# A change to a kernel

A Trainium2 kernel in Tile for eight cores. Each change is traced through the code before it is run; then its result is given, and at the end why.

## The inputs

From the reference program:

~~~python
kernel_name = 'mk_xattn_seq_d1_seqx_r2_a74199'
~~~

The reference program's inputs, by name, type and shape, before any split over the cores:

~~~text
x: bfloat16 [2, 2048, 640]
ctx_2048: bfloat16 [2, 77, 1024]
fside_Bx4x4_0: bfloat16 [2, 4, 4]
L0_xattn_w_q: bfloat16 [640, 640]
L0_xattn_w_k: bfloat16 [1024, 640]
L0_xattn_w_v: bfloat16 [1024, 640]
L0_xattn_w_k_ip: bfloat16 [1024, 640]
L0_xattn_w_v_ip: bfloat16 [1024, 640]
L0_xattn_w_out: bfloat16 [640, 640]
L0_xattn_b_out: bfloat16 [640]
~~~

## The kernel

This version passes the check below.

~~~python
import numpy as np
from concourse import mybir, bass
from concourse.libnrt import get_dma_mask_from_physical
import concourse.libnrt as libnrt
BF = mybir.dt.bfloat16
F32 = mybir.dt.float32
ALU = mybir.AluOpType
ACTF = mybir.ActivationFunctionType
AX = mybir.AxisListType.X
def input_shard_spec():
    heads = (None, ("core_b", "hbm"))
    return {
        "x": ("core_a", ("core_b", "hbm"), None),
        "ctx_2048": ("core_a", None, None),
        "fside_Bx4x4_0": ("core_a", None, None),
        "L0_xattn_w_k": heads,
        "L0_xattn_w_v": heads,
        "L0_xattn_w_k_ip": heads,
        "L0_xattn_w_v_ip": heads,
    }
def phys(logical, arm):
    return libnrt.logical_to_physical_core_id(logical, arm.pa.node_id, trn_type="TRN2")
def popcount(v):
    return bin(v).count("1")
def correction_weights():
    w = np.zeros((128, 5, 77), np.float32)
    for i in range(4):
        for g in range(5):
            w[32 * i + g, g, 0:69] = -1.0
            w[32 * i + 5 + g, g, 69:77] = -1.0
            for base, value in ((10, -9984.0), (15, -16.0)):
                for m in range(4):
                    w[32 * i + base + m, g, 73 + m] = value
                w[32 * i + base + 4, g, 69:73] = value
    return w
def kernel(tc, ins, outs):
    nc = tc.nc
    bf_np = mybir.dt.np(BF)
    x, out = ins["x"], outs[0]
    ctx, bbox = ins["ctx_2048"], ins["fside_Bx4x4_0"]
    wk, wv = ins["L0_xattn_w_k"], ins["L0_xattn_w_v"]
    wki, wvi = ins["L0_xattn_w_k_ip"], ins["L0_xattn_w_v_ip"]
    wq, wout, bout = ins["L0_xattn_w_q"], ins["L0_xattn_w_out"], ins["L0_xattn_b_out"]
    ov = out.rearrange("b (q c p) d -> p c (b q) d", q=4, c=4, p=128)
    POOL, SP = mybir.EngineType.Pool, mybir.EngineType.SP
    ident_d = nc.inline_tensor(np.eye(128, dtype=np.float32).astype(bf_np), name="ident_d")
    cw_d = nc.inline_tensor(correction_weights().astype(bf_np), name="cw_d")
    rows = np.arange(128)
    pos = np.zeros((4, 128, 8), np.float32)
    pos[:, :, 0] = ((rows % 64).astype(np.float32) / np.float32(63))[None]
    for q in range(4):
        for c in range(4):
            pos[q, :, 1 + c] = (8 * q + 2 * c + rows // 64).astype(np.float32) / np.float32(31)
    pos[:, 0:69, 5] = 1.0
    pos[:, 69:77, 6] = 1.0
    pos_d = nc.inline_tensor(pos, name="pos_d")
    with tc.sbuf_pool(name="sb", bufs=1) as sb, tc.psum_pool(name="psS", bufs=1) as psS, \
            tc.psum_pool(name="psW", bufs=4) as psW, tc.sbuf_pool(name="wk", bufs=2) as work:
        pid = nc.sync.partition_id()
        xs = sb.tile([128, 4, 640], BF, name="xs")
        wqs = sb.tile([128, 5, 640], BF, name="wqs")
        wos = sb.tile([128, 5, 640], BF, name="wos")
        ctxs = sb.tile([77, 1024], BF, name="ctxs")
        wkv = sb.tile([128, 4, 8, 160], BF, name="wkv")
        ident = sb.tile([128, 128], BF, name="ident")
        cw = sb.tile([128, 5, 77], BF, name="cw")
        posn = sb.tile([128, 8], F32, name="posn")
        bb = sb.tile([128, 16], BF, name="bb")
        bb32 = sb.tile([128, 4, 4], F32, name="bb32")
        brow = sb.tile([128, 640], BF, name="brow")
        nc.sync.dma_start(out=ctxs[:], in_=ctx[0])
        nc.scalar.dma_start(out=ident[:], in_=ident_d[:, :])
        for n, w in enumerate((wki, wk, wvi, wv)):
            eng = nc.sync if n % 2 else nc.scalar
            eng.dma_start(out=wkv[:, n], in_=w.rearrange("(p j) n -> p j n", j=8))
        nc.sync.dma_start(out=xs[:], in_=x[0].rearrange("(c p) d -> p c d", p=128))
        nc.scalar.dma_start(out=wqs[:], in_=wq.rearrange("(k p) n -> p k n", p=128))
        nc.sync.dma_start(out=cw[:], in_=cw_d[:, :, :])
        nc.sync.dma_start(out=posn[:], in_=pos_d[bass.ds(pid % 4, 1), :, :].rearrange("o p c -> p (o c)"))
        nc.scalar.dma_start(out=bb[:], in_=bbox.rearrange("o m k -> o (m k)").broadcast_to([128, 16]))
        nc.scalar.dma_start(out=brow[:], in_=bout[None, :].broadcast_to([128, 640]))
        nc.sync.dma_start(out=wos[:], in_=wout.rearrange("(g p) n -> p g n", p=128))
        ctxT = sb.tile([128, 8, 77], BF, name="ctxT")
        ctxI = sb.tile([128, 8, 77], BF, name="ctxI")
        nc.gpsimd.memset(ctxI[:], 0.0)
        cv = ctxs[:].rearrange("t (p j) -> t j p", j=8)
        for j0 in (0, 4):
            tp = psW.tile([128, 4, 128], BF, name="tp", tag="w")
            for j in range(4):
                nc.tensor.transpose(tp[:, j, 0:77], cv[:, j0 + j, :], ident[0:77, 0:77])
            nc.vector.tensor_copy(ctxT[:, j0:j0 + 4, :], tp[:, :, 0:77])
            nc.scalar.copy(ctxI[:, j0:j0 + 4, 69:77], tp[:, :, 69:77])
        kv = psW.tile([128, 2, 160], F32, name="kv", tag="w")
        kvp = psW.tile([128, 2, 160], F32, name="kvp", tag="w")
        for s, o in ((0, kv), (2, kvp)):
            for j in range(8):
                nc.tensor.matmul(o[0:77, 0, :], lhsT=ctxI[:, j, :], rhs=wkv[:, s, j, :], start=j == 0, stop=False)
            for j in range(8):
                nc.tensor.matmul(o[0:69, 0, :], lhsT=ctxT[:, j, 0:69], rhs=wkv[:, s + 1, j, :], start=False, stop=j == 7)
        kown = sb.tile([77, 160], BF, name="kown")
        vown = sb.tile([77, 2, 160], BF, name="vown")
        nc.scalar.activation(kown[:], kv[0:77, 0, :], ACTF.Copy, scale=float(32 ** -0.5))
        nc.vector.tensor_scalar(out=vown[:, 0, :], in0=kvp[0:77, 0, :], scalar1=posn[0:77, 5:6], scalar2=None, op0=ALU.mult)
        nc.vector.tensor_scalar(out=vown[:, 1, :], in0=kvp[0:77, 0, :], scalar1=posn[0:77, 6:7], scalar2=None, op0=ALU.mult)
        kt_ps = psW.tile([32, 5, 128], BF, name="kt_ps", tag="w")
        for g in range(5):
            nc.tensor.transpose(kt_ps[:, g, 0:77], kown[:, 32 * g:32 * g + 32], ident[0:77, 0:77])
        ktown = sb.tile([32, 5, 77], BF, name="ktown")
        nc.vector.tensor_copy(ktown[:], kt_ps[:, :, 0:77])
        kT = sb.tile([128, 5, 77], BF, name="kT")
        vt = sb.tile([77, 640], BF, name="vt")
        vi = sb.tile([77, 640], BF, name="vi")
        alls = [sb.tile([128, 8, 640], BF, name=f"all{c}") for c in range(4)]
        ress = [sb.tile([128, 640], BF, name=f"res{c}") for c in range(4)]
        with tc.collective(replica_groups=[list(range(8))],
                           shared_outs=[kT[:], vt[:], vi[:]] + [a[:] for a in alls], sems=5) as cc:
            for arm in tc.SwitchCoreId(engines=[POOL], n=256):
                r = arm.logical % 8
                base, q = arm.logical - r, r % 4
                me = phys(arm.logical, arm)
                transfers = []
                for t in range(4):
                    p = phys(base + r - q + t, arm)
                    mask = 0x000f << (4 * t)
                    def to(ap):
                        return [bass.Dst(ap, rid=arm.pa.rid, pnc=p % 8, write_sem=cc.sems[4].sem)]
                    kp = []
                    for j in range(5):
                        g, i = divmod(5 * q + j, 4)
                        kp.append(([bass.Src(ktown[:, j, :])], to(kT[32 * i:32 * i + 32, g, :])))
                    transfers.append(bass.RemoteDMATransfer(dma_engine_mask=mask, pieces=kp + [
                        ([bass.Src(vown[:, 0, :])], to(vt[:, 160 * q:160 * q + 160])),
                        ([bass.Src(vown[:, 1, :])], to(vi[:, 160 * q:160 * q + 160])),
                    ]))
                cc.remote_dma_fused(transfers)
            cc.wait_inc(cc.sems[4], 16, acquire=[kT[:], vt[:], vi[:]])
            xT = sb.tile([128, 5, 512], BF, name="xT")
            for k in range(5):
                tp = psW.tile([128, 4, 128], BF, name="tpx", tag="w")
                for c in range(4):
                    nc.tensor.transpose(tp[:, c, :], xs[:, c, 128 * k:128 * k + 128], ident[:])
                (nc.vector.tensor_copy if k % 2 else nc.scalar.copy)(xT[:, k, :], tp[:].rearrange("p c r -> p (c r)"))
            qT = sb.tile([128, 5, 512], BF, name="qT")
            for g in range(5):
                qp = psW.tile([128, 512], F32, name="qp", tag="w")
                for k in range(5):
                    nc.tensor.matmul(qp[:], lhsT=wqs[:, k, 128 * g:128 * g + 128], rhs=xT[:, k, :], start=k == 0, stop=k == 4)
                (nc.scalar.copy if g % 2 else nc.vector.tensor_copy)(qT[:, g, :], qp[:])
            nc.gpsimd.tensor_copy(bb32[:].rearrange("p m k -> p (m k)"), bb[:])
            inx = sb.tile([128, 2, 4], F32, name="inx")
            iny = sb.tile([128, 2, 4, 4], F32, name="iny")
            ins_ = sb.tile([128, 4, 4], F32, name="ins_")
            mk = sb.tile([128, 4, 5], F32, name="mk")
            nc.vector.tensor_scalar(out=inx[:, 0], in0=bb32[:, :, 0], scalar1=posn[:, 0:1], scalar2=None, op0=ALU.is_le)
            nc.vector.tensor_scalar(out=inx[:, 1], in0=bb32[:, :, 2], scalar1=posn[:, 0:1], scalar2=None, op0=ALU.is_ge)
            nc.vector.tensor_tensor(out=inx[:, 0], in0=inx[:, 0], in1=inx[:, 1], op=ALU.mult)
            yv = posn[:, 1:5][:, :, None].broadcast_to([128, 4, 4])
            nc.vector.tensor_tensor(out=iny[:, 0], in0=bb32[:, None, :, 1].broadcast_to([128, 4, 4]), in1=yv, op=ALU.is_le)
            nc.vector.tensor_tensor(out=iny[:, 1], in0=bb32[:, None, :, 3].broadcast_to([128, 4, 4]), in1=yv, op=ALU.is_ge)
            nc.vector.tensor_tensor(out=iny[:, 0], in0=iny[:, 0], in1=iny[:, 1], op=ALU.mult)
            nc.vector.tensor_tensor(out=ins_[:], in0=iny[:, 0], in1=inx[:, 0:1, :].broadcast_to([128, 4, 4]), op=ALU.mult)
            nc.vector.tensor_scalar(out=mk[:, :, 0:4], in0=ins_[:], scalar1=-1.0, scalar2=1.0, op0=ALU.mult, op1=ALU.add)
            nc.vector.tensor_reduce(out=mk[:, :, 4], in_=ins_[:], axis=AX, op=ALU.max)
            cm = sb.tile([128, 4, 4, 32], BF, name="cm")
            nc.gpsimd.memset(cm[:], 0.0)
            mk8 = sb.tile([128, 4, 8], F32, name="mk8")
            for lo in (10, 15):
                nc.vector.tensor_copy(cm[:, :, :, lo:lo + 5], mk[:][:, :, None, :].broadcast_to([128, 4, 4, 5]))
            nc.vector.tensor_scalar(out=mk8[:, :, 0:4], in0=mk[:, :, 4:5].broadcast_to([128, 4, 4]), scalar1=-10000.0, scalar2=None, op0=ALU.mult)
            nc.vector.tensor_scalar(out=mk8[:, :, 4:8], in0=mk[:, :, 0:4], scalar1=-10000.0, scalar2=None, op0=ALU.mult)
            xb = sb.tile([128, 4, 640], F32, name="xb")
            for c in range(4):
                nc.gpsimd.tensor_tensor(out=xb[:, c, :], in0=xs[:, c, :], in1=brow[:], op=ALU.add)
            onest = sb.tile([77, 2, 32], BF, name="onest")
            nc.vector.tensor_copy(onest[:, 0, :], posn[0:77, 5:6].broadcast_to([77, 32]))
            nc.vector.tensor_copy(onest[:, 1, :], posn[0:77, 6:7].broadcast_to([77, 32]))
            corr = sb.tile([128, 512], BF, name="corr")
            P = sb.tile([77, 2, 5, 4, 256], BF, name="P")
            oT = sb.tile([128, 5, 512], BF, name="oT")
            for h in range(2):
                for c in (2 * h, 2 * h + 1):
                    sm = psS.tile([128, 4, 512], F32, name="sm", tag="s")
                    for g in range(5):
                        for i in range(4):
                            nc.tensor.matmul(sm[:, i, 77 * g:77 * g + 77], lhsT=qT[32 * i:32 * i + 32, g, 128 * c:128 * c + 128],
                                             rhs=kT[32 * i:32 * i + 32, g, :], start=True, stop=True, tile_position=(32 * i, 0))
                    smv = sm[:, :, 0:385].rearrange("p i (g t) -> p i g t", g=5)
                    nc.vector.tensor_reduce(out=cm[:, c, :, 0:5], in_=smv[:, :, :, 0:69], axis=AX, op=ALU.max)
                    mip = work.tile([128, 4, 5, 8], F32, name="mip")
                    for i in range(4):
                        nc.vector.tensor_tensor(out=mip[:, i], in0=smv[:, i, :, 69:77], in1=mk8[:, c:c + 1, :].broadcast_to([128, 5, 8]), op=ALU.add)
                    nc.vector.tensor_reduce(out=cm[:, c, :, 5:10], in_=mip[:], axis=AX, op=ALU.max)
                    tc_ps = psW.tile([128, 128], BF, name="tc_ps", tag="w")
                    nc.tensor.transpose(tc_ps[:], cm[:, c].rearrange("p i s -> p (i s)"), ident[:])
                    nc.vector.tensor_copy(corr[:, 128 * c:128 * c + 128], tc_ps[:])
                hs = slice(256 * h, 256 * h + 256)
                for g0 in (0, 2, 4):
                    ng = min(2, 5 - g0)
                    st = psS.tile([128, 4, 512], F32, name="st", tag="s")
                    for dg in range(ng):
                        g = g0 + dg
                        for i in range(4):
                            rs = slice(32 * i, 32 * i + 32)
                            o = st[0:77, i, 256 * dg:256 * dg + 256]
                            nc.tensor.matmul(o, lhsT=kT[rs, g, :], rhs=qT[rs, g, hs], start=True, stop=False, tile_position=(32 * i, 0))
                        for i in range(4):
                            rs = slice(32 * i, 32 * i + 32)
                            o = st[0:77, i, 256 * dg:256 * dg + 256]
                            nc.tensor.matmul(o, lhsT=cw[rs, g, :], rhs=corr[rs, hs], start=False, stop=True, tile_position=(32 * i, 0))
                    nc.scalar.activation(P[:, h, g0:g0 + ng].rearrange("p g i r -> p i g r"),
                                         st[0:77, :, 0:256 * ng].rearrange("p i (g r) -> p i g r", g=ng), ACTF.Exp)
                for g in range(5):
                    o2 = psW.tile([128, 2, 256], F32, name="o2", tag="w")
                    d2 = psW.tile([128, 2, 256], F32, name="d2", tag="w")
                    for t, v in ((0, vt), (1, vi)):
                        for i in range(4):
                            cs = slice(32 * i, 32 * i + 32)
                            hd = 4 * g + i
                            nc.tensor.matmul(o2[cs, t, :], lhsT=v[:, 32 * hd:32 * hd + 32], rhs=P[:, h, g, i, :],
                                             start=True, stop=True, tile_position=(0, 32 * i))
                        for i in range(4):
                            cs = slice(32 * i, 32 * i + 32)
                            nc.tensor.matmul(d2[cs, t, :], lhsT=onest[:, t, :], rhs=P[:, h, g, i, :],
                                             start=True, stop=True, tile_position=(0, 32 * i))
                    on = work.tile([128, 2, 256], BF, name="on")
                    ds = work.tile([128, 2, 256], F32, name="ds")
                    nc.vector.reciprocal(ds[:], d2[:])
                    nc.vector.tensor_tensor(out=on[:], in0=o2[:], in1=ds[:], op=ALU.mult)
                    nc.gpsimd.tensor_tensor(out=oT[:, g, hs], in0=on[:, 0, :], in1=on[:, 1, :], op=ALU.add)
                for c in (2 * h, 2 * h + 1):
                    for n0 in (0, 320):
                        op = psW.tile([128, 320], F32, name="op", tag="w")
                        for g in range(5):
                            nc.tensor.matmul(op[:], lhsT=oT[:, g, 128 * c:128 * c + 128], rhs=wos[:, g, n0:n0 + 320],
                                             start=g == 0, stop=g == 4)
                        nc.vector.tensor_tensor(out=ress[c][:, n0:n0 + 320], in0=op[:], in1=xb[:, c, n0:n0 + 320], op=ALU.add)
                    for arm in tc.SwitchCoreId(engines=[POOL, SP], n=256):
                        r = arm.logical % 8
                        base = arm.logical - r
                        p0 = phys(base, arm)
                        if r == 0:
                            nc.sync.dma_start(out=ov[:, c, 0, :], in_=ress[c][:])
                            tot = sum(popcount(get_dma_mask_from_physical(phys(base + s, arm), p0)) for s in range(1, 8))
                            cc.wait_inc(cc.sems[c], tot, acquire=[alls[c][:]])
                            nc.sync.dma_start(out=ov[:, c, 1:8, :], in_=alls[c][:, 1:8, :])
                        else:
                            cc.remote_dma(alls[c][:, r, :], ress[c][:], remote_sem=cc.sems[c], pid=p0 % 8,
                                          routing_id=arm.pa.rid,
                                          dma_engine_mask=get_dma_mask_from_physical(phys(arm.logical, arm), p0))
~~~

## The check

Each version is built for the chip and then run in the instruction-level simulator with its race detector on. The run must end, and the outputs must be finite and agree with the reference within bounds. A version can fail by a data race, a semaphore race, a deadlock, NaN or inf, wrong values, a read of memory that it has not written, or a refusal by the build. The simulator fills memory that was never written with NaN and refuses most reads of bytes that still belong to an earlier tile. Tile gives a tile its slot at its first write; tiles of one tag take their slots in the order in which the code first writes them, while other ready work may be reordered; a deadlock over slots is found when the kernel is built.

## Change 1, to the kernel above

~~~diff
--- before.py
+++ after.py
@@ -54,9 +54,9 @@
     pos[:, 0:69, 5] = 1.0
     pos[:, 69:77, 6] = 1.0
     pos_d = nc.inline_tensor(pos, name="pos_d")
+    PE, ACT, DVE = mybir.EngineType.PE, mybir.EngineType.Activation, mybir.EngineType.DVE
     with tc.sbuf_pool(name="sb", bufs=1) as sb, tc.psum_pool(name="psS", bufs=1) as psS, \
             tc.psum_pool(name="psW", bufs=4) as psW, tc.sbuf_pool(name="wk", bufs=2) as work:
-        pid = nc.sync.partition_id()
         xs = sb.tile([128, 4, 640], BF, name="xs")
         wqs = sb.tile([128, 5, 640], BF, name="wqs")
         wos = sb.tile([128, 5, 640], BF, name="wos")
@@ -68,89 +68,67 @@
         bb = sb.tile([128, 16], BF, name="bb")
         bb32 = sb.tile([128, 4, 4], F32, name="bb32")
         brow = sb.tile([128, 640], BF, name="brow")
+        nc.scalar.preload_act_table_set("natural_log_exp_and_others")
+        pid = nc.gpsimd.partition_id()
         nc.sync.dma_start(out=ctxs[:], in_=ctx[0])
         nc.scalar.dma_start(out=ident[:], in_=ident_d[:, :])
         for n, w in enumerate((wki, wk, wvi, wv)):
-            eng = nc.sync if n % 2 else nc.scalar
-            eng.dma_start(out=wkv[:, n], in_=w.rearrange("(p j) n -> p j n", j=8))
+            nc.scalar.dma_start(out=wkv[:, n], in_=w.rearrange("(p j) n -> p j n", j=8))
         nc.sync.dma_start(out=xs[:], in_=x[0].rearrange("(c p) d -> p c d", p=128))
-        nc.scalar.dma_start(out=wqs[:], in_=wq.rearrange("(k p) n -> p k n", p=128))
-        nc.sync.dma_start(out=cw[:], in_=cw_d[:, :, :])
-        nc.sync.dma_start(out=posn[:], in_=pos_d[bass.ds(pid % 4, 1), :, :].rearrange("o p c -> p (o c)"))
-        nc.scalar.dma_start(out=bb[:], in_=bbox.rearrange("o m k -> o (m k)").broadcast_to([128, 16]))
-        nc.scalar.dma_start(out=brow[:], in_=bout[None, :].broadcast_to([128, 640]))
+        nc.sync.dma_start(out=wqs[:], in_=wq.rearrange("(k p) n -> p k n", p=128))
         nc.sync.dma_start(out=wos[:], in_=wout.rearrange("(g p) n -> p g n", p=128))
+        nc.gpsimd.dma_start(out=posn[:], in_=pos_d[bass.ds(pid % 4, 1), :, :].rearrange("o p c -> p (o c)"))
+        nc.gpsimd.dma_start(out=bb[:], in_=bbox.rearrange("o m k -> o (m k)").broadcast_to([128, 16]))
+        nc.gpsimd.dma_start(out=cw[:], in_=cw_d[:, :, :])
+        nc.gpsimd.dma_start(out=brow[:], in_=bout[None, :].broadcast_to([128, 640]))
         ctxT = sb.tile([128, 8, 77], BF, name="ctxT")
         ctxI = sb.tile([128, 8, 77], BF, name="ctxI")
-        nc.gpsimd.memset(ctxI[:], 0.0)
-        cv = ctxs[:].rearrange("t (p j) -> t j p", j=8)
-        for j0 in (0, 4):
-            tp = psW.tile([128, 4, 128], BF, name="tp", tag="w")
-            for j in range(4):
-                nc.tensor.transpose(tp[:, j, 0:77], cv[:, j0 + j, :], ident[0:77, 0:77])
-            nc.vector.tensor_copy(ctxT[:, j0:j0 + 4, :], tp[:, :, 0:77])
-            nc.scalar.copy(ctxI[:, j0:j0 + 4, 69:77], tp[:, :, 69:77])
-        kv = psW.tile([128, 2, 160], F32, name="kv", tag="w")
-        kvp = psW.tile([128, 2, 160], F32, name="kvp", tag="w")
-        for s, o in ((0, kv), (2, kvp)):
-            for j in range(8):
-                nc.tensor.matmul(o[0:77, 0, :], lhsT=ctxI[:, j, :], rhs=wkv[:, s, j, :], start=j == 0, stop=False)
-            for j in range(8):
-                nc.tensor.matmul(o[0:69, 0, :], lhsT=ctxT[:, j, 0:69], rhs=wkv[:, s + 1, j, :], start=False, stop=j == 7)
         kown = sb.tile([77, 160], BF, name="kown")
         vown = sb.tile([77, 2, 160], BF, name="vown")
-        nc.scalar.activation(kown[:], kv[0:77, 0, :], ACTF.Copy, scale=float(32 ** -0.5))
-        nc.vector.tensor_scalar(out=vown[:, 0, :], in0=kvp[0:77, 0, :], scalar1=posn[0:77, 5:6], scalar2=None, op0=ALU.mult)
-        nc.vector.tensor_scalar(out=vown[:, 1, :], in0=kvp[0:77, 0, :], scalar1=posn[0:77, 6:7], scalar2=None, op0=ALU.mult)
-        kt_ps = psW.tile([32, 5, 128], BF, name="kt_ps", tag="w")
-        for g in range(5):
-            nc.tensor.transpose(kt_ps[:, g, 0:77], kown[:, 32 * g:32 * g + 32], ident[0:77, 0:77])
         ktown = sb.tile([32, 5, 77], BF, name="ktown")
-        nc.vector.tensor_copy(ktown[:], kt_ps[:, :, 0:77])
         kT = sb.tile([128, 5, 77], BF, name="kT")
         vt = sb.tile([77, 640], BF, name="vt")
         vi = sb.tile([77, 640], BF, name="vi")
+        xT = sb.tile([128, 5, 512], BF, name="xT")
+        qT = sb.tile([128, 5, 512], BF, name="qT")
+        inx = sb.tile([128, 2, 4], F32, name="inx")
+        iny = sb.tile([128, 2, 4, 4], F32, name="iny")
+        ins_ = sb.tile([128, 4, 4], F32, name="ins_")
+        mk = sb.tile([128, 4, 5], F32, name="mk")
+        cm = sb.tile([128, 4, 4, 32], BF, name="cm")
+        corr = sb.tile([128, 512], BF, name="corr")
+        cmask = sb.tile([128, 512], BF, name="cmask")
+        xb = sb.tile([128, 4, 640], F32, name="xb")
+        onest = sb.tile([77, 2, 32], BF, name="onest")
+        oT = sb.tile([128, 5, 512], BF, name="oT")
         alls = [sb.tile([128, 8, 640], BF, name=f"all{c}") for c in range(4)]
         ress = [sb.tile([128, 640], BF, name=f"res{c}") for c in range(4)]
-        with tc.collective(replica_groups=[list(range(8))],
-                           shared_outs=[kT[:], vt[:], vi[:]] + [a[:] for a in alls], sems=5) as cc:
-            for arm in tc.SwitchCoreId(engines=[POOL], n=256):
-                r = arm.logical % 8
-                base, q = arm.logical - r, r % 4
-                me = phys(arm.logical, arm)
-                transfers = []
-                for t in range(4):
-                    p = phys(base + r - q + t, arm)
-                    mask = 0x000f << (4 * t)
-                    def to(ap):
-                        return [bass.Dst(ap, rid=arm.pa.rid, pnc=p % 8, write_sem=cc.sems[4].sem)]
-                    kp = []
-                    for j in range(5):
-                        g, i = divmod(5 * q + j, 4)
-                        kp.append(([bass.Src(ktown[:, j, :])], to(kT[32 * i:32 * i + 32, g, :])))
-                    transfers.append(bass.RemoteDMATransfer(dma_engine_mask=mask, pieces=kp + [
-                        ([bass.Src(vown[:, 0, :])], to(vt[:, 160 * q:160 * q + 160])),
-                        ([bass.Src(vown[:, 1, :])], to(vi[:, 160 * q:160 * q + 160])),
-                    ]))
-                cc.remote_dma_fused(transfers)
-            cc.wait_inc(cc.sems[4], 16, acquire=[kT[:], vt[:], vi[:]])
-            xT = sb.tile([128, 5, 512], BF, name="xT")
-            for k in range(5):
-                tp = psW.tile([128, 4, 128], BF, name="tpx", tag="w")
-                for c in range(4):
-                    nc.tensor.transpose(tp[:, c, :], xs[:, c, 128 * k:128 * k + 128], ident[:])
-                (nc.vector.tensor_copy if k % 2 else nc.scalar.copy)(xT[:, k, :], tp[:].rearrange("p c r -> p (c r)"))
-            qT = sb.tile([128, 5, 512], BF, name="qT")
-            for g in range(5):
-                qp = psW.tile([128, 512], F32, name="qp", tag="w")
-                for k in range(5):
-                    nc.tensor.matmul(qp[:], lhsT=wqs[:, k, 128 * g:128 * g + 128], rhs=xT[:, k, :], start=k == 0, stop=k == 4)
-                (nc.scalar.copy if g % 2 else nc.vector.tensor_copy)(qT[:, g, :], qp[:])
-            nc.gpsimd.tensor_copy(bb32[:].rearrange("p m k -> p (m k)"), bb[:])
-            inx = sb.tile([128, 2, 4], F32, name="inx")
-            iny = sb.tile([128, 2, 4, 4], F32, name="iny")
-            ins_ = sb.tile([128, 4, 4], F32, name="ins_")
-            mk = sb.tile([128, 4, 5], F32, name="mk")
+        nc.gpsimd.memset(ctxI[:], 0.0)
+        nc.gpsimd.memset(cm[:], 0.0)
+        def copy(engine, o, i):
+            (nc.scalar.copy if engine is ACT else nc.vector.tensor_copy)(o, i)
+        def ctx_transposed():
+            cv = ctxs[:].rearrange("t (p j) -> t j p", j=8)
+            for j0 in (0, 4):
+                tp = psW.tile([128, 4, 128], BF, name="tp", tag="w")
+                for j in range(4):
+                    nc.tensor.transpose(tp[:, j, 0:77], cv[:, j0 + j, :], ident[0:77, 0:77])
+                copy(DVE, ctxT[:, j0:j0 + 4, :], tp[:, :, 0:77])
+                copy(ACT, ctxI[:, j0:j0 + 4, 69:77], tp[:, :, 69:77])
+        def project_context(s):
+            o = psW.tile([128, 160], F32, name="kv", tag="w")
+            for j in range(8):
+                nc.tensor.matmul(o[0:77, :], lhsT=ctxI[:, j, :], rhs=wkv[:, s, j, :], start=j == 0, stop=False)
+            for j in range(8):
+                nc.tensor.matmul(o[0:69, :], lhsT=ctxT[:, j, 0:69], rhs=wkv[:, s + 1, j, :], start=False, stop=j == 7)
+            return o
+        def x_transposed(k, engine):
+            tp = psW.tile([128, 4, 128], BF, name="tpx", tag="w")
+            for c in range(4):
+                nc.tensor.transpose(tp[:, c, :], xs[:, c, 128 * k:128 * k + 128], ident[:])
+            copy(engine, xT[:, k, :], tp[:].rearrange("p c r -> p (c r)"))
+        def masks():
+            nc.vector.tensor_copy(bb32[:].rearrange("p m k -> p (m k)"), bb[:])
             nc.vector.tensor_scalar(out=inx[:, 0], in0=bb32[:, :, 0], scalar1=posn[:, 0:1], scalar2=None, op0=ALU.is_le)
             nc.vector.tensor_scalar(out=inx[:, 1], in0=bb32[:, :, 2], scalar1=posn[:, 0:1], scalar2=None, op0=ALU.is_ge)
             nc.vector.tensor_tensor(out=inx[:, 0], in0=inx[:, 0], in1=inx[:, 1], op=ALU.mult)
@@ -161,89 +139,156 @@
             nc.vector.tensor_tensor(out=ins_[:], in0=iny[:, 0], in1=inx[:, 0:1, :].broadcast_to([128, 4, 4]), op=ALU.mult)
             nc.vector.tensor_scalar(out=mk[:, :, 0:4], in0=ins_[:], scalar1=-1.0, scalar2=1.0, op0=ALU.mult, op1=ALU.add)
             nc.vector.tensor_reduce(out=mk[:, :, 4], in_=ins_[:], axis=AX, op=ALU.max)
-            cm = sb.tile([128, 4, 4, 32], BF, name="cm")
-            nc.gpsimd.memset(cm[:], 0.0)
-            mk8 = sb.tile([128, 4, 8], F32, name="mk8")
             for lo in (10, 15):
                 nc.vector.tensor_copy(cm[:, :, :, lo:lo + 5], mk[:][:, :, None, :].broadcast_to([128, 4, 4, 5]))
-            nc.vector.tensor_scalar(out=mk8[:, :, 0:4], in0=mk[:, :, 4:5].broadcast_to([128, 4, 4]), scalar1=-10000.0, scalar2=None, op0=ALU.mult)
-            nc.vector.tensor_scalar(out=mk8[:, :, 4:8], in0=mk[:, :, 0:4], scalar1=-10000.0, scalar2=None, op0=ALU.mult)
-            xb = sb.tile([128, 4, 640], F32, name="xb")
-            for c in range(4):
-                nc.gpsimd.tensor_tensor(out=xb[:, c, :], in0=xs[:, c, :], in1=brow[:], op=ALU.add)
-            onest = sb.tile([77, 2, 32], BF, name="onest")
             nc.vector.tensor_copy(onest[:, 0, :], posn[0:77, 5:6].broadcast_to([77, 32]))
             nc.vector.tensor_copy(onest[:, 1, :], posn[0:77, 6:7].broadcast_to([77, 32]))
-            corr = sb.tile([128, 512], BF, name="corr")
-            P = sb.tile([77, 2, 5, 4, 256], BF, name="P")
-            oT = sb.tile([128, 5, 512], BF, name="oT")
-            for h in range(2):
-                for c in (2 * h, 2 * h + 1):
-                    sm = psS.tile([128, 4, 512], F32, name="sm", tag="s")
-                    for g in range(5):
+            tm = psW.tile([128, 4, 128], BF, name="tm", tag="w")
+            for c in range(4):
+                nc.tensor.transpose(tm[:, c, :], cm[:, c].rearrange("p i s -> p (i s)"), ident[:])
+            nc.vector.tensor_copy(cmask[:], tm[:].rearrange("p c r -> p (c r)"))
+        def queries(c):
+            cs = slice(128 * c, 128 * c + 128)
+            qa = psW.tile([128, 4, 128], F32, name="qa", tag="w")
+            qb = psW.tile([128, 128], F32, name="qb", tag="w")
+            for g in range(5):
+                o = qa[:, g, :] if g < 4 else qb[:]
+                for k in range(5):
+                    nc.tensor.matmul(o, lhsT=wqs[:, k, 128 * g:128 * g + 128], rhs=xT[:, k, cs], start=k == 0, stop=k == 4)
+            copy(ACT, qT[:, 0:4, cs], qa[:])
+            copy(ACT, qT[:, 4, cs], qb[:])
+        def row_scores(c):
+            cs = slice(128 * c, 128 * c + 128)
+            sm = [psS.tile([128, 2, 512], F32, name=f"sm{a}", tag=f"s{a}") for a in range(2)]
+            for i in range(4):
+                rs = slice(32 * i, 32 * i + 32)
+                nc.tensor.matmul(sm[i // 2][:, i % 2, 0:385], lhsT=cmask[rs, cs], rhs=cw[rs].rearrange("p g t -> p (g t)"),
+                                 start=True, stop=False, tile_position=(32 * i, 0))
+            for g in range(5):
+                for i in range(4):
+                    rs = slice(32 * i, 32 * i + 32)
+                    nc.tensor.matmul(sm[i // 2][:, i % 2, 77 * g:77 * g + 77], lhsT=qT[rs, g, cs], rhs=kT[rs, g, :],
+                                     start=False, stop=g == 4, tile_position=(32 * i, 0))
+            for a in range(2):
+                v = sm[a][:, :, 0:385].rearrange("p i (g t) -> p i g t", g=5)
+                nc.vector.tensor_reduce(out=cm[:, c, 2 * a:2 * a + 2, 0:5], in_=v[:, :, :, 0:69], axis=AX, op=ALU.max)
+                nc.vector.tensor_reduce(out=cm[:, c, 2 * a:2 * a + 2, 5:10], in_=v[:, :, :, 69:77], axis=AX, op=ALU.max)
+        def corrections(c):
+            cs = slice(128 * c, 128 * c + 128)
+            t = psW.tile([128, 128], BF, name="t", tag="w")
+            nc.tensor.transpose(t[:], cm[:, c].rearrange("p i s -> p (i s)"), ident[:])
+            nc.vector.tensor_copy(corr[:, cs], t[:])
+        def key_scores(c):
+            cs = slice(128 * c, 128 * c + 128)
+            P = work.tile([77, 4, 5, 128], BF, name="P")
+            st = [psS.tile([128, 2, 4, 128], F32, name=f"st{a}", tag=f"s{a}") for a in range(2)]
+            sl = [psW.tile([128, 2, 128], F32, name=f"sl{b}", tag="w") for b in range(2)]
+            def pair(o, i, g):
+                rs = slice(32 * i, 32 * i + 32)
+                return ((o, kT[rs, g, :], qT[rs, g, cs], True, (32 * i, 0)), (o, cw[rs, g, :], corr[rs, cs], False, (32 * i, 0)))
+            order = []
+            for g in range(4):
+                ps = [pair(st[i // 2][0:77, i % 2, g, :], i, g) for i in range(4)]
+                order += [p[0] for p in ps] + [p[1] for p in ps]
+            for a in range(2):
+                ps = [pair(sl[b][0:77, a, :], 2 * a + b, 4) for b in range(2)]
+                order += [p[0] for p in ps] + [p[1] for p in ps]
+            for o, l, r, first, pos_ in order:
+                nc.tensor.matmul(o, lhsT=l, rhs=r, start=first, stop=not first, tile_position=pos_)
+            for a in range(2):
+                nc.scalar.activation(P[:, 2 * a:2 * a + 2, 0:4, :], st[a][0:77], ACTF.Exp)
+            for b in range(2):
+                nc.scalar.activation(P[:, b:4:2, 4, :], sl[b][0:77], ACTF.Exp)
+            return P
+        def values(c, P):
+            cs = slice(128 * c, 128 * c + 128)
+            for g0, ng in ((0, 2), (2, 2), (4, 1)):
+                d2 = psW.tile([128, 2, ng, 128], F32, name="d2", tag="w")
+                o2 = psW.tile([128, 2, ng, 128], F32, name="o2", tag="w")
+                for t in range(2):
+                    for i in range(4):
+                        nc.tensor.matmul(d2[32 * i:32 * i + 32, t], lhsT=onest[:, t, :], rhs=P[:, i, g0:g0 + ng, :],
+                                         start=True, stop=True, tile_position=(0, 32 * i))
+                for t, v in ((0, vt), (1, vi)):
+                    for g in range(ng):
                         for i in range(4):
-                            nc.tensor.matmul(sm[:, i, 77 * g:77 * g + 77], lhsT=qT[32 * i:32 * i + 32, g, 128 * c:128 * c + 128],
-                                             rhs=kT[32 * i:32 * i + 32, g, :], start=True, stop=True, tile_position=(32 * i, 0))
-                    smv = sm[:, :, 0:385].rearrange("p i (g t) -> p i g t", g=5)
-                    nc.vector.tensor_reduce(out=cm[:, c, :, 0:5], in_=smv[:, :, :, 0:69], axis=AX, op=ALU.max)
-                    mip = work.tile([128, 4, 5, 8], F32, name="mip")
-                    for i in range(4):
-                        nc.vector.tensor_tensor(out=mip[:, i], in0=smv[:, i, :, 69:77], in1=mk8[:, c:c + 1, :].broadcast_to([128, 5, 8]), op=ALU.add)
-                    nc.vector.tensor_reduce(out=cm[:, c, :, 5:10], in_=mip[:], axis=AX, op=ALU.max)
-                    tc_ps = psW.tile([128, 128], BF, name="tc_ps", tag="w")
-                    nc.tensor.transpose(tc_ps[:], cm[:, c].rearrange("p i s -> p (i s)"), ident[:])
-                    nc.vector.tensor_copy(corr[:, 128 * c:128 * c + 128], tc_ps[:])
-                hs = slice(256 * h, 256 * h + 256)
-                for g0 in (0, 2, 4):
-                    ng = min(2, 5 - g0)
-                    st = psS.tile([128, 4, 512], F32, name="st", tag="s")
-                    for dg in range(ng):
-                        g = g0 + dg
-                        for i in range(4):
-                            rs = slice(32 * i, 32 * i + 32)
-                            o = st[0:77, i, 256 * dg:256 * dg + 256]
-                            nc.tensor.matmul(o, lhsT=kT[rs, g, :], rhs=qT[rs, g, hs], start=True, stop=False, tile_position=(32 * i, 0))
-                        for i in range(4):
-                            rs = slice(32 * i, 32 * i + 32)
-                            o = st[0:77, i, 256 * dg:256 * dg + 256]
-                            nc.tensor.matmul(o, lhsT=cw[rs, g, :], rhs=corr[rs, hs], start=False, stop=True, tile_position=(32 * i, 0))
-                    nc.scalar.activation(P[:, h, g0:g0 + ng].rearrange("p g i r -> p i g r"),
-                                         st[0:77, :, 0:256 * ng].rearrange("p i (g r) -> p i g r", g=ng), ACTF.Exp)
+                            hd = 4 * (g0 + g) + i
+                            nc.tensor.matmul(o2[32 * i:32 * i + 32, t, g, :], lhsT=v[:, 32 * hd:32 * hd + 32], rhs=P[:, i, g0 + g, :],
+                                             start=True, stop=True, tile_position=(0, 32 * i))
+                rd = work.tile([128, 2, ng, 128], F32, name=f"rd{ng}")
+                on = work.tile([128, 2, ng, 128], BF, name=f"on{ng}")
+                nc.scalar.activation(rd[:], d2[:], ACTF.Ln)
+                nc.scalar.activation(rd[:], rd[:], ACTF.Exp, scale=-1.0)
+                nc.vector.tensor_tensor(out=on[:], in0=o2[:], in1=rd[:], op=ALU.mult)
+                nc.vector.tensor_tensor(out=oT[:, g0:g0 + ng, cs], in0=on[:, 0], in1=on[:, 1], op=ALU.add)
+        def project_out(cc, c):
+            for n0 in (0, 320):
+                op = psW.tile([128, 320], F32, name="op", tag="w")
                 for g in range(5):
-                    o2 = psW.tile([128, 2, 256], F32, name="o2", tag="w")
-                    d2 = psW.tile([128, 2, 256], F32, name="d2", tag="w")
-                    for t, v in ((0, vt), (1, vi)):
-                        for i in range(4):
-                            cs = slice(32 * i, 32 * i + 32)
-                            hd = 4 * g + i
-                            nc.tensor.matmul(o2[cs, t, :], lhsT=v[:, 32 * hd:32 * hd + 32], rhs=P[:, h, g, i, :],
-                                             start=True, stop=True, tile_position=(0, 32 * i))
-                        for i in range(4):
-                            cs = slice(32 * i, 32 * i + 32)
-                            nc.tensor.matmul(d2[cs, t, :], lhsT=onest[:, t, :], rhs=P[:, h, g, i, :],
-                                             start=True, stop=True, tile_position=(0, 32 * i))
-                    on = work.tile([128, 2, 256], BF, name="on")
-                    ds = work.tile([128, 2, 256], F32, name="ds")
-                    nc.vector.reciprocal(ds[:], d2[:])
-                    nc.vector.tensor_tensor(out=on[:], in0=o2[:], in1=ds[:], op=ALU.mult)
-                    nc.gpsimd.tensor_tensor(out=oT[:, g, hs], in0=on[:, 0, :], in1=on[:, 1, :], op=ALU.add)
-                for c in (2 * h, 2 * h + 1):
-                    for n0 in (0, 320):
-                        op = psW.tile([128, 320], F32, name="op", tag="w")
-                        for g in range(5):
-                            nc.tensor.matmul(op[:], lhsT=oT[:, g, 128 * c:128 * c + 128], rhs=wos[:, g, n0:n0 + 320],
-                                             start=g == 0, stop=g == 4)
-                        nc.vector.tensor_tensor(out=ress[c][:, n0:n0 + 320], in0=op[:], in1=xb[:, c, n0:n0 + 320], op=ALU.add)
-                    for arm in tc.SwitchCoreId(engines=[POOL, SP], n=256):
-                        r = arm.logical % 8
-                        base = arm.logical - r
-                        p0 = phys(base, arm)
-                        if r == 0:
-                            nc.sync.dma_start(out=ov[:, c, 0, :], in_=ress[c][:])
-                            tot = sum(popcount(get_dma_mask_from_physical(phys(base + s, arm), p0)) for s in range(1, 8))
-                            cc.wait_inc(cc.sems[c], tot, acquire=[alls[c][:]])
-                            nc.sync.dma_start(out=ov[:, c, 1:8, :], in_=alls[c][:, 1:8, :])
-                        else:
-                            cc.remote_dma(alls[c][:, r, :], ress[c][:], remote_sem=cc.sems[c], pid=p0 % 8,
-                                          routing_id=arm.pa.rid,
-                                          dma_engine_mask=get_dma_mask_from_physical(phys(arm.logical, arm), p0))
+                    nc.tensor.matmul(op[:], lhsT=oT[:, g, 128 * c:128 * c + 128], rhs=wos[:, g, n0:n0 + 320],
+                                     start=g == 0, stop=g == 4)
+                nc.vector.tensor_tensor(out=ress[c][:, n0:n0 + 320], in0=op[:], in1=xb[:, c, n0:n0 + 320], op=ALU.add)
+            for arm in tc.SwitchCoreId(engines=[POOL, SP], n=256):
+                r = arm.logical % 8
+                base = arm.logical - r
+                p0 = phys(base, arm)
+                if r == 0:
+                    nc.sync.dma_start(out=ov[:, c, 0, :], in_=ress[c][:])
+                    tot = sum(popcount(get_dma_mask_from_physical(phys(base + s, arm), p0)) for s in range(1, 8))
+                    cc.wait_inc(cc.sems[c], tot, acquire=[alls[c][:]])
+                    nc.sync.dma_start(out=ov[:, c, 1:8, :], in_=alls[c][:, 1:8, :])
+                else:
+                    cc.remote_dma(alls[c][:, r, :], ress[c][:], remote_sem=cc.sems[c], pid=p0 % 8,
+                                  routing_id=arm.pa.rid,
+                                  dma_engine_mask=get_dma_mask_from_physical(phys(arm.logical, arm), p0))
+        def exchange(cc, sem, pieces):
+            for arm in tc.SwitchCoreId(engines=[POOL], n=256):
+                r = arm.logical % 8
+                base, q = arm.logical - r, r % 4
+                transfers = []
+                for t in range(4):
+                    p = phys(base + r - q + t, arm)
+                    transfers.append(bass.RemoteDMATransfer(dma_engine_mask=0x000f << (4 * t), pieces=[
+                        ([bass.Src(a)], [bass.Dst(b, rid=arm.pa.rid, pnc=p % 8, write_sem=cc.sems[sem].sem)])
+                        for a, b in pieces(q)]))
+                cc.remote_dma_fused(transfers)
+        def k_pieces(q):
+            for j in range(5):
+                g, i = divmod(5 * q + j, 4)
+                yield ktown[:, j, :], kT[32 * i:32 * i + 32, g, :]
+        def v_pieces(q):
+            yield vown[:, 0, :], vt[:, 160 * q:160 * q + 160]
+            yield vown[:, 1, :], vi[:, 160 * q:160 * q + 160]
+        with tc.collective(replica_groups=[list(range(8))],
+                           shared_outs=[kT[:], vt[:], vi[:]] + [a[:] for a in alls], sems=6) as cc, \
+                tc.manual_schedule(engines={PE, ACT, DVE}):
+            ctx_transposed()
+            ko = project_context(0)
+            nc.scalar.activation(kown[:], ko[0:77, :], ACTF.Copy, scale=float(32 ** -0.5))
+            kt_ps = psW.tile([32, 5, 128], BF, name="kt_ps", tag="w")
+            for g in range(5):
+                nc.tensor.transpose(kt_ps[:, g, 0:77], kown[:, 32 * g:32 * g + 32], ident[0:77, 0:77])
+            nc.vector.tensor_copy(ktown[:], kt_ps[:, :, 0:77])
+            exchange(cc, 4, k_pieces)
+            for k in range(5):
+                x_transposed(k, DVE if k % 2 else ACT)
+            masks()
+            vo = project_context(2)
+            nc.vector.tensor_scalar(out=vown[:, 0, :], in0=vo[0:77, :], scalar1=posn[0:77, 5:6], scalar2=None, op0=ALU.mult)
+            nc.vector.tensor_scalar(out=vown[:, 1, :], in0=vo[0:77, :], scalar1=posn[0:77, 6:7], scalar2=None, op0=ALU.mult)
+            exchange(cc, 5, v_pieces)
+            for c in range(4):
+                nc.gpsimd.tensor_tensor(out=xb[:, c, :], in0=xs[:, c, :], in1=brow[:], op=ALU.add)
+            cc.wait_inc(cc.sems[4], 16, acquire=[kT[:]])
+            queries(0)
+            cc.wait_inc(cc.sems[5], 16, acquire=[vt[:], vi[:]])
+            for c in range(4):
+                row_scores(c)
+                if c < 3:
+                    queries(c + 1)
+                corrections(c)
+                P = key_scores(c)
+                if c:
+                    project_out(cc, c - 1)
+                values(c, P)
+            project_out(cc, 3)
~~~

### Trace

1. Hunks in order.
 - Hunk 1 names PE, ACT and DVE and removes `nc.sync.partition_id()`.
 - Hunk 2 preloads an activation table set, moves `pid`, `posn`, `bb`, `cw` and `brow` to the Pool queue and the weights to SP/ACT. It hoists the SBUF tiles and adds `cmask`. It turns the body into functions:
   - `project_context` (one-bank `kv`), `x_transposed` and `masks` (adds `tm`, `cmask`)
   - `queries` (per 128-row chunk, `qa`/`qb`)
   - `row_scores` (tags `s0`, `s1`)
   - `corrections`
   - `key_scores` (`st`, plus `sl0`/`sl1` on tag "w")
 - Hunk 3 adds `values` (reciprocal by Ln then Exp), `project_out`, `exchange` split over semaphores 4 and 5 (`sems=6`), and the ordered main body under `tc.manual_schedule`.

2. PSUM space. Tags `s0` and `s1` each hold one [128,2,512] F32 tile, 4 KiB, so two banks each: four in all. `psW` has four one-bank slots. The total is 8 banks. `qa` is 4*128*4 = 2048 bytes, `d2` at ng=2 is 2*2*128*4 = 2048, `st` is two banks. No matmul output crosses a bank: `sm[...][:, i % 2, 0:385]` is 1540 bytes. Space closes.

3. Could `psW` deadlock? `tp` twice, `kv`, `kt_ps`, five `tpx`, `tm`, `kv`, then `qa`, `qb`. Each is read by copies that follow at once. In the loop, `queries` holds two, `corrections` one, `key_scores` two (`sl0`, `sl1`), `project_out` one, `values` two per group. The first writes come in that order, and no reader needs a tile written later. `st` waits for the two reduces of `sm`; the next `sm` waits for the Exp reads of `st`, issued earlier on ACT. No cycle is visible. The inner rules of `manual_schedule` are not printed.

4. Semaphores. A core receives from the four cores of its group, each on a four-engine mask, `0x000f << (4 * t)`: 4*4 = 16 on semaphore 4 for K, and 16 on semaphore 5 for V. The earlier fused send of seven pieces also used 16, so the increment is per engine of the mask, not per piece. The two waits use different semaphores, so a V increment cannot satisfy K's wait. `kT` is acquired before `queries(0)`; `vt`, `vi` before `row_scores(0)`, hence before `values(0)`. The output semaphores 0..3 keep their code.

5. First reads. `cm` is cleared by `nc.gpsimd.memset(cm[:], 0.0)`; `masks` fills columns 10:20. The transpose into `tm` then reads all 32 columns per i, with 0:10 zero. `cmask` is written before `row_scores`. `ctxI` is cleared before its columns 69:77 are copied. `onest`, `bb32` and `posn` are written before use. `oT` for chunk c is filled for g 0..4 by groups (0,2), (2,2), (4,1). No unwritten byte appears.

6. Does the mask matmul equal the old `mip`? Rows 10+m give -9984 and rows 15+m give -16 at column 73+m; rows 14 and 19 hit 69:73. That makes -10000*mask, as `mk8` did. Rows 0:10 of `cmask` are zero, so the -1 entries add nothing. The opening matmul has `start=True` over 0:385, setting those bits; the five g matmuls with `start=False` then add. Per bank only one i writes. Values agree.

7. `values`: `P[:, i, g0:g0 + ng, :]` matches the layout [77, i, g, row]. `sl[b]` index a means i = 2a+b, and `P[:, b:4:2, 4, :]` is that set. The denominators: if no box covers a row, columns 69:73 are unmasked; otherwise one of 73:77 is. So the maximum is never near -10000 and its bf16 rounding is small; each sum is near 1 or more. Ln and Exp share `natural_log_exp_and_others`. No NaN arises here, and the reciprocal is accurate enough.

8. Column tiles in `values`: four i write quadrants 32i of one bank. Different column tiles may share a bank on disjoint partitions, so this closes.

9. Row tiles. The Trainium skill's PSUM page states that different row tiles may not access one bank at the same time and that software must order them; two such TensorE writes into one bank × quadrant raise a collision. `row_scores`: i=0,1 go to the two banks of `sm[0]`, i=2,3 to those of `sm[1]`. `st` likewise gives each i its own bank for g 0..3. Both close.

10. `sl`: `pair(sl[b][0:77, a, :], 2 * a + b, 4)`. Each `sl[b]` is [128,2,128] F32, 1 KiB, inside one bank.
 - a=0: key i=0 -> sl0, key i=1 -> sl1, correction i=0 -> sl0, correction i=1 -> sl1.
 - a=1: key i=2 -> sl0 (row 64), key i=3 -> sl1 (row 96), then the corrections.
 So sl0's bank takes writes from row tile 0 and row tile 64, and sl1's from 32 and 96, all on partitions 0:77, the same quadrants.

11. Does anything order correction i=0 into sl0 against key i=2 into sl0? Only correction i=1 lies between, on row tile 32 and bank sl1. The skill's TensorE page gives a start spacing of about 4 ns between different row tiles, while N=128 streams for 53 ns warm. The streams therefore overlap. Both are on PE, where in-order start and end do not separate the writes in time. Tile's dependency tracking gives two TensorE instructions queue order only, which does not suffice across row tiles. Disjoint columns (a=0, a=1) do not help: the collision is by bank and quadrant. The `start=True` of a=1 is issued only after a=0's sums, so the values would be right if the matmuls ran one after another. The pattern recurs for c = 0..3. The earlier kernel wrote each i of every g, g=4 included, to `st[0:77, i, ...]`, a separate bank.

12. Remaining places. `nc.vector.tensor_tensor(out=on[:], in0=o2[:], in1=rd[:], ...)` has one PSUM input, which is legal. The Pool adds touch SBUF only. `preload_act_table_set` and `manual_schedule` are builder calls whose rules are not printed.

13. Weighing. Semaphores, slots, layout and arithmetic close. The one fault found is step 11: unordered row-tile writes into one PSUM bank, on every core in the first `key_scores`. It depends on the checker modelling PE row-tile overlap, so some chance of a pass remains. The forecast is a PSUM bank conflict reported as a race.

Verdict before the run: it fails with a data race (chance of passing: 36 in 100).

### Result

The version failed with a data race.

~~~text
concourse.bass_interp.WorkerRaceCondition: Worker process crashed during simulation: 1 (exit code 1), 2 (exit code 1), 3 (exit code 1), 4 (exit code 1), 5 (exit code 1), 6 (exit code 1), 7 (exit code 1), 8 (exit code 1)
Worker 1 raised bass_rust.PsumBankConflict: PSUM bank conflict (core 0): PE WRITE(sl0_890) and the earlier PE WRITE(sl0_890) both use PSUM bank 4, partitions 0-31, and nothing orders them: the earlier instruction is PE instruction #358 and engine PE is only synchronized with PE instructions through #288. PSUM collision: two Tensor Engine matmuls from different row tiles (stationary operands at SBUF partitions 0 and 64, tiling mode 32x128) write the same PSUM bank quadrant (partitions 0-76 and 0-76) without ordering. The PE array runs different row tiles of one tiling mode concurrently; on trn2 [cut]
Prior Instruction I-926 :  PE Matmult out=[dt.float32@sl0_890_set:[[256, 77], [1, 128]]] in=[dt.bfloat16@corr_148_set:[[512, 32], [1, 128]], dt.bfloat16@cw_112_set+308:[[385, 32], [1, 77]]] start_tensor_calc=False stop_tensor_calc=True tile_size=(32, 128) tile_position=(0, 0) ldweights=False  layer=timed_kernel
Current Instruction I-928 :  PE Matmult out=[dt.float32@sl0_890_set+128:[[256, 77], [1, 128]]] in=[dt.bfloat16@qT_142_set+165888:[[2560, 32], [1, 128]], dt.bfloat16@kT_138_set+24948:[[385, 32], [1, 77]]] start_tensor_calc=True stop_tensor_calc=False tile_size=(32, 128) tile_position=(64, 0) ldweights=False  layer=timed_kernel
Prior Instruction Traceback:
File "kernel.py", line 290, in kernel
P = key_scores(c)
File "kernel.py", line 197, in key_scores
nc.tensor.matmul(o, lhsT=l, rhs=r, start=first, stop=not first, tile_position=pos_)
~~~

## Trying a fix

Steps 10 and 11 found this: I-926 is correction i=0 (tile_position (0, 0)), I-928 is key i=2 (64, 0), both in `sl0_890`, PSUM bank 4. `sl1` repeats it with 32 and 96. A repair must give each row tile its own bank; `psW` has four.

~~~diff
--- before.py
+++ after.py
@@ -183,5 +183,5 @@
             P = work.tile([77, 4, 5, 128], BF, name="P")
             st = [psS.tile([128, 2, 4, 128], F32, name=f"st{a}", tag=f"s{a}") for a in range(2)]
-            sl = [psW.tile([128, 2, 128], F32, name=f"sl{b}", tag="w") for b in range(2)]
+            sl = [psW.tile([128, 128], F32, name=f"sl{i}", tag="w") for i in range(4)]
             def pair(o, i, g):
                 rs = slice(32 * i, 32 * i + 32)
@@ -191,13 +191,12 @@
                 ps = [pair(st[i // 2][0:77, i % 2, g, :], i, g) for i in range(4)]
                 order += [p[0] for p in ps] + [p[1] for p in ps]
-            for a in range(2):
-                ps = [pair(sl[b][0:77, a, :], 2 * a + b, 4) for b in range(2)]
-                order += [p[0] for p in ps] + [p[1] for p in ps]
+            ps = [pair(sl[i][0:77, :], i, 4) for i in range(4)]
+            order += [p[0] for p in ps] + [p[1] for p in ps]
             for o, l, r, first, pos_ in order:
                 nc.tensor.matmul(o, lhsT=l, rhs=r, start=first, stop=not first, tile_position=pos_)
             for a in range(2):
                 nc.scalar.activation(P[:, 2 * a:2 * a + 2, 0:4, :], st[a][0:77], ACTF.Exp)
-            for b in range(2):
-                nc.scalar.activation(P[:, b:4:2, 4, :], sl[b][0:77], ACTF.Exp)
+            for i in range(4):
+                nc.scalar.activation(P[:, i, 4, :], sl[i][0:77, :], ACTF.Exp)
             return P
         def values(c, P):
~~~

Each `sl` bank now receives only one row tile's key and correction, so queue order suffices. The four tiles fill all four `psW` slots; their earlier holders are read by copies or adds issued before, and the next `op` waits only for an `Exp` already issued, so no slot cycle arises. PSUM stays at eight banks. Code after the first `key_scores` has not been shown to run, so a hidden fault there is the main risk; a pass is likely. Chance of passing: 82 in 100.

The patched version passed the check.

The run confirms that four one-bank `sl` tiles pass this check; the patched version was not run on a chip. It cures the fault and gives up the two-tile packing: g = 4 holds all four `psW` slots. "must give each row tile its own bank" is too strong: ordering would also do. "copies or adds" is wrong: o2's reader multiplies, and d2's is `ACTF.Ln`. No other place needs mending.

## Why change 1 failed

The deciding rule stands in the message and in the Trainium skill's PSUM page. Before the change, `st[0:77, i, ...]` gave each i its own bank for every g, so queue order within one row tile was enough.

The rule is the chip's own: that page reports error 1004 for such writes at four or more columns, and these have 128. This kernel on a chip is not run.

The trace in hindsight. The forecast was right, and step 11 named the reported pair. The `sl1` pair it implies, correction 1 against key 3, is the same pattern; the message does not name it, and no run tested it alone.

Step 1 misplaces code: it puts `queries`, `row_scores`, `corrections`, `key_scores` and the writes of `tm` and `cmask` under hunk 2, though those bodies are added in the third hunk. It also says that the weights move to SP/ACT; they were on those two queues already, and the change only sends `wk` and `wv` from SP to ACT and `wqs` from ACT to SP. Step 3 says that each of the first tiles on "w" is read by copies; the second `kv` is read by two multiplies into `vown`. This does not alter the slot order.

Step 13's doubt, whether "the checker" models row-tile overlap, is settled by the message. Steps 3 and 12 left `manual_schedule` and `preload_act_table_set` open; the patched version keeps both and passes.

To carry over. When a change packs TensorE outputs of several row tiles into fewer PSUM tiles, list for each bank quadrant which `tile_position` rows write it; two different rows of one tiling mode need an ordering beyond queue order, even on disjoint columns.
